# A change to a kernel

A Trainium2 kernel in raw Bass for eight cores. Each change is traced through the code before it is run; then its result is given, and at the end why.

## The inputs

From the reference program:

~~~python
kernel_name = 'mk_seq_postln_d2_jaxref_1024_30f440'
~~~

The reference program's inputs, by name, type and shape, before any split over the cores:

~~~text
L0_attn_x: float32 [8, 2048, 1024]
L0_attn_Wi: float32 [128, 1024]
L0_attn_bi: float32 [128]
L0_attn_Ws: float32 [128, 1024]
L0_attn_bs: float32 [128]
L0_attn_Wo: float32 [1024, 128]
L0_attn_bo: float32 [1024]
L0_attn_A: float32 [128, 128]
L0_attn_B: float32 [128, 128]
L0_attn_C: float32 [128, 128]
L0_ffn_gate_w: float32 [8, 1024]
L0_ffn_gate_b: float32 [8]
L0_ffn_w1: float32 [8, 1024, 4096]
L0_ffn_b1: float32 [8, 4096]
L0_ffn_w2: float32 [8, 4096, 1024]
L0_ffn_b2: float32 [8, 1024]
L1_attn_Wk: float32 [1024, 1024]
L1_attn_Wq: float32 [1024, 1024]
L1_attn_Wv: float32 [1024, 1024]
L1_attn_Wu: float32 [1024, 1024]
L1_attn_kln_w: float32 [64]
L1_attn_kln_b: float32 [64]
L1_attn_qln_w: float32 [64]
L1_attn_qln_b: float32 [64]
L1_ffn_W_r: float32 [1024, 1024]
L1_ffn_W_k: float32 [1024, 1024]
L1_ffn_W_v: float32 [1024, 1024]
L1_ffn_mu_r: float32 [1024]
L1_ffn_mu_k: float32 [1024]
~~~

## The kernel

This version passes the check below. Parts that the changes do not touch are left out, as marked.

~~~python
import contextlib
import numpy as np
import concourse.bass as bass
import concourse.mybir as mybir
from concourse.bass_utils import run_bass_kernel_spmd
F32 = mybir.dt.float32
BF16 = mybir.dt.bfloat16
U32 = mybir.dt.uint32
AF = mybir.ActivationFunctionType
ALU = mybir.AluOpType
AX = mybir.AxisListType
T = 2048
D = 1024
NE = 8
CAP = 640
HALF = CAP // 2
XTRA = T - CAP
ROWS = NE * T
MAIN = NE * CAP
NTILE = T // 128
EPS = 1e-5
LIM = 40.0
SEG = 64
NSEG = T // SEG
TOL = 2.0 ** -6
HELD = ("dma_start", "indirect_dma_start", "dma_start_transpose")
ENGS = ("tensor", "scalar", "vector", "sync", "gpsimd")
def build():
    nc = bass.Bass("TRN2", target_bir_lowering=False)
    def din(name, shape, dtype=F32):
        return nc.dram_tensor(name, list(shape), dtype, kind="ExternalInput").ap()
    def scratch(name, shape, dtype):
        return nc.dram_tensor(name, list(shape), dtype, kind="Internal").ap()
# ... lines 34 to 40 left out
    cp_d = din("cp", [128, 24])
    cb_d = din("cb", [128, 640], BF16)
    lnrow_d = din("lnrow", [1, 256])
    w1_d = din("w1", [NE, 16, 128, 2048])
# ... lines 45 to 49 left out
    out_d = nc.dram_tensor("out", [T, D], F32, kind="ExternalOutput").ap()
    x1_d = scratch("x1s", [T, D], F32)
    x2_d = scratch("x2s", [T, D], F32)
    xg_d = scratch("xgs", [ROWS, D], BF16)
    yb_d = scratch("ybs", [ROWS, D], F32)
    wc_d = scratch("wcs", [2, D, D], BF16)
    rc_d = scratch("rcs", [16, T], F32)
    lo_d = scratch("los", [1, T], F32)
# ... lines 58 to 61 left out
    def place(name, shape, dtype, off):
        per = int(np.prod(shape[1:])) * mybir.dt.size(dtype)
        assert off + per <= 212832, (name, off, per)
        return nc.alloc_sbuf_tensor_at(name, list(shape), dtype, offset=base + off)[:]
    O1, O2, OH, OX, OY, OB, OM = 0, 65536, 131072, 172032, 192512, 200704, 208896
    W1 = place("W1", [128, 16, 8, 256], BF16, O1)
    W2 = place("W2", [128, 32, D], BF16, O2)
    hT = place("hT", [128, 32, CAP], BF16, OH)
    xgT = [place(f"xgT{i}", [128, 8, CAP], BF16, OX + i * 10240) for i in range(2)]
    yst = [place(f"yst{i}", [128, D], F32, OY + i * 4096) for i in range(2)]
    b2r = place("b2r", [128, D], F32, OB)
    cf = place("cf", [128, 310], F32, OM)
    cb = place("cb", [128, 384], BF16, OM + 1280)
    LG = place("LG", [128, NTILE, NE], F32, OM + 2048)
# ... lines 76 to 79 left out
    MX = place("MX", [128, NTILE], F32, OM + 3200)
# ... lines 81 to 85 left out
    bi, bs = cf[:, 0:1], cf[:, 1:2]
    qlw, qlb, klw, klb = (cf[:, i:i + 1] for i in (2, 3, 4, 5))
    mur, muk = cf[:, 6:14], cf[:, 14:22]
    b1c = cf[:, 22:278]
# ... lines 90 to 95 left out
    OF = OH + 32768
# ... lines 97 to 108 left out
    AT = place("AT", [128, 128], BF16, OY + 6144)
    BT = place("BT", [128, 128], BF16, OY + 6400)
    CN = place("CN", [128, 128], BF16, OY + 6656)
# ... lines 112 to 152 left out
    ps = nc.psum_tensor("ps", [128, 8, 512], F32).__enter__()[:]
# ... lines 154 to 157 left out
    seen = {e: {} for e in ENGS}
    own = {"tensor": "p", "scalar": "a", "vector": "v", "gpsimd": "g"}
    def E(eng, method, *args, w=(), s=None, n=1, **kw):
        need = []
        for tok in w:
            if tok is None:
                continue
            sn, v = tok
            if seen[eng].get(sn, 0) < v:
                seen[eng][sn] = v
                need.append(tok)
        if s is not None:
            s = side[0] + s
            cnt[s] = cnt.get(s, 0) + n
        into[eng].append((method, args, kw, need, s, n))
        return (s, cnt[s]) if s is not None else None
    def DV(method, *args, w=(), **kw):
        return E("vector", method, *args, w=w, s="v", **kw)
    def AC(method, *args, w=(), **kw):
        return E("scalar", method, *args, w=w, s="a", **kw)
    def GP(method, *args, w=(), **kw):
        return E("gpsimd", method, *args, w=w, s="g", **kw)
    def MM(*args, w=(), inc=False, s="p", **kw):
        in_array[0] = None
        return E("tensor", "matmul", *args, w=w, s=(s if inc else None), skip_group_check=True, **kw)
    in_array = [None]
    def hold(name, weights):
        if in_array[0] != name:
            E("tensor", "ldweights", weights)
            in_array[0] = name
    def held(out, weights, rhs, w, s):
        return E("tensor", "held_", out, weights, rhs, w=w, s=s)
    def DMA(eng, sem, out, in_, w=(), **kw):
        return E(eng, "dma_start", out=out, in_=in_, w=w, s=sem, n=16, **kw)
    def V(s):
        return (side[0] + s, cnt.get(side[0] + s, 0))
    @contextlib.contextmanager
    def only_if(flag_ap, tok, name):
        before = tuple((k, v) for k, v in cnt.items() if k[0] != "~")
# ... lines 197 to 212 left out
    def chain():
        last = [None]
        def X(eng, method, *args, **kw):
            dma = method in HELD
            last[0] = E(eng, method, *args, w=(last[0],), s="d" + eng[:2] if dma else own[eng], n=16 if dma else 1,
                        **kw)
        return X
# ... lines 220 to 233 left out
    for nt in range(4):
# ... lines 235 to 237 left out
        if nt == 0:
            t_cb = DMA("sync", "lcb", cb, cb_d[:, 0:384])
            DMA("sync", "lw3", CNf, CN_d)
            DMA("sync", "lw3", WoF, WoT_d)
            t_lw3f = V("lw3")
            t_ln = DMA("sync", "ll", lnr, lnrow_d)
    def in_tile(d, i):
        return d[i * 128:(i + 1) * 128, :]
# ... lines 246 to 264 left out
    def cast_x(nt):
        cast[nt, 0] = DV("tensor_copy", xTb[nt][:, 0:4, :], xTf[nt][:, 0:4, :], w=(t_xf[nt, 0],))
        cast[nt, 2] = GP("tensor_copy", xTb[nt][:, 6:8, :], xTf[nt][:, 6:8, :], w=(t_xf[nt, 1],))
        cast[nt, 1] = DV("tensor_copy", xTb[nt][:, 4:6, :], xTf[nt][:, 4:6, :], w=(t_xf[nt, 1],))
    def xb(nt, k):
        return cast[nt, 0 if k < 4 else 1 if k < 6 else 2]
# ... lines 271 to 276 left out
    def sp_mm(nt, k):
        def f():
            st["sp", nt] = MM(ps[:, 4, :], WsB[:, k, :], xTb[nt][:, k, :], start=(k == 0), stop=(k == 7),
                              w=(t_lw2, xb(nt, k), st.get(("spe", nt - 1))), inc=(k == 7))
        return f
    def sp_ev(nt):
        def f():
            lo = nt * 512
            t0 = DV("tensor_scalar", spf[:, lo:lo + 512], ps[:, 4, :], bs, None, ALU.add,
                    w=(st["sp", nt], t_bib, t_lc))
            st["spe", nt] = DV("tensor_copy", spb[:, lo:lo + 512], spf[:, lo:lo + 512], w=(t0,))
        return f
    def c_mm(S, nt, k, bank, name, free=None):
        def f():
            b = ps[:, bank, :]
            lo = nt * 512
            last = 10 if nt == 0 and name != "c1" else 9
            if k < 8:
                t = MM(b, BWi[:, k, :], xTb[nt][:, k, :], start=(k == 0), stop=False, w=(t_bwi, xb(nt, k), free))
            elif k == 8:
                t = MM(b, BT, bib, start=False, stop=False, w=(t_bib,))
            elif k == 9 and nt == 0:
                t = MM(b[:, NSEG:512], AT, spb[:, 0:512 - NSEG], start=False, stop=True, w=(st["spe", 0], t_lw2),
                       inc=(k == last))
# ... lines 301 to 315 left out
    def load_w1(e, c, w=()):
        t_w1[e, c] = DMA("gpsimd", f"w1{c}", W1[:, c].rearrange("p k h -> p (k h)"), w1_d[e, c], w=w)
    def load_w2(e, c, w=()):
        t_w2[e, c] = DMA("gpsimd", f"w2{c}", W2[:, 2 * c:2 * c + 2].rearrange("p k o -> p (k o)"), w2_d[e, c], w=w)
    def bound():
        for j in range(4):
            op = ALU.max if j % 2 == 0 else ALU.add
            t = DV("tensor_reduce", lns[:, j:j + 1], lnr[:, j * 64:(j + 1) * 64], AX.X, op,
                   apply_absolute_value=True, w=(t_ln,))
        t = DV("scalar_tensor_tensor", lns[:, 4:5], lns[:, 0:1], 8.0, lns[:, 1:2], ALU.mult, ALU.add, w=(t,))
        t = DV("scalar_tensor_tensor", lns[:, 5:6], lns[:, 2:3], 8.0, lns[:, 3:4], ALU.mult, ALU.add, w=(t,))
        t = DV("tensor_tensor", lns[:, 6:7], lns[:, 4:5], lns[:, 5:6], ALU.mult, w=(t,))
        t = DV("tensor_scalar", lns[:, 7:8], lns[:, 6:7], 8.0 * LIM, None, ALU.is_gt, w=(t,))
        st["fl2"] = DV("tensor_copy", flag[0:1, 1:2], lns[:, 7:8], w=(t,))
    def three(dst, src, n, t, shape):
        r = [x[:, 0:n].rearrange("p (c e) -> p c e", e=NE) if shape else x[:, 0:n] for x in g24]
        t = DV("tensor_copy", dst(0), src, w=(t,))
        t = DV("tensor_tensor", r[0], src, dst(0), ALU.subtract, w=(t,))
        t = DV("tensor_copy", dst(1), r[0], w=(t,))
        t = DV("tensor_tensor", r[1], r[0], dst(1), ALU.subtract, w=(t,))
        return DV("tensor_copy", dst(2), r[1], w=(t,))
    def cast_o():
        st["cn"] = DV("tensor_copy", CN, CNf, w=(t_lw3f,))
        st["wo"] = GP("tensor_copy", WoB, WoF, w=(t_lw3f,))
        st["g3"] = three(lambda r: gw3[:, :, r, :], gwT, 64, t_lc, True)
    def woc():
        for j in range(2):
            t = MM(ps[:, 6 + j, :], CN, WoB[:, j * 512:(j + 1) * 512], start=True, stop=True,
                   w=(st["cn"], st["wo"], t_bwi), inc=(j == 1))
        st["woc"] = DV("tensor_copy", WoC, ps[:, 6:8, :], w=(t,))
    def woc_t():
        for c in range(8):
            t = MM(ps[:, 6 + c // 4, (c % 4) * 128:(c % 4 + 1) * 128], WoB[:, c * 128:(c + 1) * 128], CN, start=True,
                   stop=True, w=(st["woc"],), inc=(c == 7))
        st["wct"] = DV("tensor_copy", WoCT, ps[:, 6:8, :], w=(t,))
# ... lines 351 to 364 left out
    def at(t, f):
        sched.setdefault(t, []).append(f)
    def spread(items, t0, t1):
        for j, f in enumerate(items):
            at(t0 + (t1 - t0) * j // len(items), f)
    for nt in range(1, 4):
# ... lines 371 to 386 left out
    for n in range(47, 128):
        if late and not (n >= 70 and (n - 70) % 10 < 4):
            at(n, late.pop(0))
    def post(S, nx):
        def load_x(i, tok=None):
            S["lx", i] = DMA("sync", f"lt{i % nx}", xt[i % nx], in_tile(x_d, i), w=(tok,))
        def store_x(i):
            S["x1s", i] = DMA("sync", f"sx{i % nx}", in_tile(x1_d, i), xt[i % nx], w=(S["x1", i],))
        def tile_z(i, after, act):
            b = 0 if after and i % 2 else 2
            sl = slice(i * 128, (i + 1) * 128)
            z = xt[i % nx]
            def mm(j, k):
                def f():
                    if j == 0 and k == 0:
                        S["st", i] = DV("tensor_tensor", stb[:, sl], tanh[:, sl], spf[:, sl], ALU.add,
                                        w=(S["h", i], st["spe", 3]))
                    if k == 0:
                        MM(ps[:, b + j, :], stb[:, sl], WoC[:, j * 512:(j + 1) * 512], start=True, stop=False,
                           w=(S["st", i], st["woc"], S.get(("zf", b)), S["h", 15] if after else None))
                    else:
                        S["zm", i] = MM(ps[:, b + j, :], ones_b[0:3, :], b3[:, j * 512:(j + 1) * 512], start=False,
                                        stop=True, w=(st["b3"], st["b30"], t_cb), inc=(j == 1))
                return f
# ... lines 411 to 424 left out
            def root(t, s):
                t = DV("tensor_scalar", ve[:, i:i + 1], mv[:, i, 1:2], s, EPS, ALU.mult, ALU.add, w=(t,))
                S["rs", i] = GP("tensor_tensor", rs[:, i:i + 1], ve[:, i:i + 1], mhalf[:, 0:1], ALU.pow, w=(t, t_mh))
            if act:
                S["root", i] = lambda: root(S["sq", i], 1.0 / D)
            return [mm(0, 0), mm(0, 1), mm(1, 0), mm(1, 1)], add
        def tile_all(i, act=False):
            mms, add = tile_z(i, True, act)
            for f in mms:
                f()
            add()
        def tile_n(i, act):
# ... lines 437 to 440 left out
            if act:
                t = DV("scalar_tensor_tensor", nmr[:, i:i + 1], mv[:, i, 0:1], -1.0, rs[:, i:i + 1], ALU.mult,
                       ALU.mult, w=(S["rs", i],))
                S["x1b", i] = AC("activation", o, z, AF.Identity, bias=nmr[:, i:i + 1], scale=rs[:, i:i + 1],
                                 w=(t, sc))
                S["x1", i] = AC("activation", z, z, AF.Identity, bias=nmr[:, i:i + 1], scale=rs[:, i:i + 1],
                                w=(S["x1b", i],))
            else:
                S["x1", i] = DV("tensor_scalar", z, z, mv[:, i, 0:1], rs[:, i:i + 1], ALU.subtract, ALU.mult,
                                w=(S["rs", i],))
                S["x1b", i] = DV("tensor_copy", o, z, w=(S["x1", i], sc))
            store_x(i)
            if i + nx < NTILE:
                S["lx", i + nx] = DMA("sync", f"lt{i % nx}", z, in_tile(x_d, i + nx), w=(S["x1s", i], S["x1b", i]))
        def gate_x(nt):
            for k in range(8):
                t = MM(ps[0:8, 4 + nt % 2, :], gwT[:, k, :], xTf[nt][:, k, :], start=(k == 0), stop=(k == 7),
                       w=(S.get(("xf", nt)), S.get(("xg", nt - 2)), t_lc, st["sg"], S["h", 15]), inc=(k == 7))
            S["xgm", nt] = t
            S["xg", nt] = AC("activation", xgE[nt % 2], ps[0:8, 4 + nt % 2, :], AF.Identity, bias=boG,
                             w=(t, S.get(("xt", nt - 2))))
        def gate_y(nt):
            bank = 6 + nt % 2
            for i in range(4):
                b = ps[:, bank, i * NE:(i + 1) * NE]
                for r in range(3):
                    MM(b, stb[:, (4 * nt + i) * 128:(4 * nt + i + 1) * 128], G3[:, r, :], start=(r == 0), stop=False,
                       w=(st["G3"], S["st", 4 * nt + 3], S["h", 15], S.get(("rf", nt - 2)), S.get("ff")))
                t = MM(b, xgE[nt % 2][:, i * 128:(i + 1) * 128], I8, start=False, stop=True, w=(S["xg", nt], t_lc),
                       inc=(i == 3))
            S["lg", nt] = S["xt", nt] = t
# ... lines 472 to 479 left out
            def ex(x):
                return x.unsqueeze(2).broadcast_to([128, n, NE])
            def al(x):
                return x.unsqueeze(1).broadcast_to([128, n, NE])
# ... lines 484 to 519 left out
        def scatter(i):
            for k in range(2):
                S["sc", i] = E("gpsimd", "indirect_dma_start", out=xg_d,
                               out_offset=bass.IndirectOffsetOnAxis(ap=posU[:, i, k:k + 1], axis=0),
                               in_=x1b[i % 12], in_offset=None, w=(S["pos"], S["x1b", i], t_zf), s=f"sc{i // 4}", n=16)
            if i % 4 == 3:
                S["scg", i // 4] = S["sc", i]
# ... lines 527 to 568 left out
    for n in range(128):
# ... lines 570 to 585 left out
        t = E("scalar", "activation", dst, o, AF.Tanh, w=w, s="ac")
        if sweep and s_ % 4 == 3:
            st["h", s_ // 4] = t
        for f in sched.pop(n, ()):
# ... lines 590 to 617 left out
    with only_if(flag[0:1, 2:3], st["fl3"], "s"):
        in_array[0] = None
        S = {}
        for nt in range(4):
# ... lines 622 to 639 left out
        for nt in range(4):
# ... lines 641 to 646 left out
            route(nt)
            for i in range(4 * nt, 4 * nt + 4):
                scatter(i)
        ends()
        for c in range(8):
            DMA("gpsimd", "w2", W2[:, 2 * c:2 * c + 2].rearrange("p k o -> p (k o)"), w2_d[0, c], w=(V("p"),))
        in_array[0] = None
    t_scat = tuple(st["scg", g] for g in range(4))
    t_x1all = tuple(st["x1s", i] for i in range(10, NTILE))
    t_vscan, t_pscan, t_gscan, t_ascan = V("v"), V("p"), V("g"), V("a")
    t_gate, t_fl, t_pos = st["gate"], st["fl"], st["posn"]
    tk = {("a", 0): t_vscan, ("a", 2): t_ascan, ("y", 4): t_gate}
    def mlp(e, row0, nst, xsrc, tx, tk, t_w1, t_w2):
        n = nst * 128
        hw = n // 2 if n > 512 else n
        nh = n // hw
        for hb in range(32):
            bk = 2 * (hb % 2)
            for k in range(8):
                for h in range(nh):
                    tk["m1", e, hb] = MM(ps[:, bk + h, 0:hw], W1[:, hb // 2, k, (hb % 2) * 128:(hb % 2 + 1) * 128],
                                         xsrc[:, k, h * hw:(h + 1) * hw], start=(k == 0), stop=(k == 7),
                                         w=(tx, t_w1[e, hb // 2], tk.get(("a", bk))),
                                         inc=(k == 7 and h == nh - 1))
            tk["a", bk] = tk["h", hb] = AC(
                "activation", hT[:, hb, 0:n].rearrange("p (h c) -> p h c", h=nh), ps[:, bk:bk + nh, 0:hw], AF.Relu,
                bias=b1c[:, e * 32 + hb:e * 32 + hb + 1], w=(tk["m1", e, hb], t_vscan, t_pscan, t_gscan, t_gate) + t_x1all)
            yield ("m1", hb)
        for s in range(nst):
            bk = 4 + 2 * (s % 2)
            for kb in range(32):
                for h in range(2):
                    t = MM(ps[:, bk + h, :], hT[:, kb, s * 128:(s + 1) * 128], W2[:, kb, h * 512:(h + 1) * 512],
                           start=(kb == 0), stop=(kb == 31),
                           w=(tk["h", kb], t_w2[e, kb // 2], tk.get(("y", bk))),
                           inc=(h == 1 and (kb == 31 or (s == nst - 1 and kb % 2 == 1))))
                if s == nst - 1 and kb % 2 == 1:
                    tk["m2", e, kb // 2] = t
                    yield ("m2", kb // 2)
            yb = yst[s % 2]
            tk["y", bk] = DV("tensor_tensor", yb, ps[:, bk:bk + 2, :], b2r, ALU.add,
                             w=(t, tk["b2", e], tk.get(("ys", s % 2))))
            tk["yv", e] = tk["y", bk]
            tk["ys", s % 2] = DMA("sync", f"sy{s % 2}", yb_d[row0 + s * 128:row0 + (s + 1) * 128, :], yb,
                                  w=(tk["y", bk],))
            yield ("y", s)
    def load_b2(e, w=()):
        tk["b2", e] = DMA("sync", "b2", b2r, b2_d[e:e + 1, :].partition_broadcast(128), w=w)
    x1p = x1_d.rearrange("(s k) d -> k s d", k=NSEG)
    def load_xg(e, w=()):
        tk["xg", e] = E("sync", "dma_start_transpose", out=xgT[e % 2], in_=xg_d[e * CAP:(e + 1) * CAP, :],
                        w=w + t_scat + (t_vscan, t_gscan, t_gate), s=f"xg{e % 2}", n=16)
    load_xg(0, w=t_x1all)
    for c in range(4, 16):
        load_w1(0, c, w=t_x1all + (t_vscan, t_gscan, tk["xg", 0]) + t_scat)
    for c in range(8, 16):
        load_w2(0, c, w=(t_pscan, tk["xg", 0]))
    load_b2(0, w=(t_vscan, t_gate, t_pscan, t_ascan) + t_x1all)
    tk["ys", 0] = t_zf
    with only_if(flag[0:1, 0:1], t_fl, "x"):
        X = chain()
        rest = xg_d[MAIN:ROWS, :].rearrange("(a p r) d -> a p (r d)", p=128, r=2)
        fill = hT[:, 0:4, :].rearrange("p a b -> p (a b)")[:, 0:2048]
        X("vector", "memset", fill, 0.0)
        for i in range(NE * XTRA // 256):
            X("sync", "dma_start", out=rest[i], in_=fill)
        row = hT[:, 0:2, :].rearrange("p a b -> p (a b)")[:, 0:D]
        for i in range(NTILE):
            for h in range(2):
                X("gpsimd", "dma_start", out=row[64 * h:64 * h + 64, :], in_=x1p[2 * i + h])
            for k in range(2):
                X("gpsimd", "indirect_dma_start", out=xg_d,
                  out_offset=bass.IndirectOffsetOnAxis(ap=posN[:, i, k:k + 1], axis=0), in_=row, in_offset=None)
        t_sc = V("dgp")
        tx, xw1, xw2 = {}, {}, {}
        for e in range(NE):
            free = (V("p"), V("a"), V("v"), t_sc)
            for c in range(16):
                xw1[e, c] = DMA("gpsimd", "w1", W1[:, c].rearrange("p k h -> p (k h)"), w1_d[e, c], w=free)
                xw2[e, c] = DMA("gpsimd", "w1", W2[:, 2 * c:2 * c + 2].rearrange("p k o -> p (k o)"), w2_d[e, c],
                                w=free)
            for c in range(16):
                xw1[e, c] = xw2[e, c] = V("w1")
            tx["b2", e] = DMA("sync", "b2", b2r, b2_d[e:e + 1, :].partition_broadcast(128), w=free)
            for r0 in range(0, XTRA, CAP):
                n = min(CAP, XTRA - r0)
                row0 = MAIN + e * XTRA + r0
                t = E("sync", "dma_start_transpose", out=xgT[0][:, :, 0:n], in_=xg_d[row0:row0 + n, :],
                      w=(V("p"), t_sc), s="xg", n=16)
                for _ in mlp(e, row0, n // 128, xgT[0], t, tx, xw1, xw2):
                    pass
        free = (V("p"), V("a"), V("v"))
        for c in range(16):
            DMA("gpsimd", "w1", W1[:, c].rearrange("p k h -> p (k h)"), w1_d[0, c], w=free)
            DMA("gpsimd", "w1", W2[:, 2 * c:2 * c + 2].rearrange("p k o -> p (k o)"), w2_d[0, c], w=free)
        DMA("sync", "b2", b2r, b2_d[0:1, :].partition_broadcast(128), w=free)
        E("sync", "dma_start_transpose", out=xgT[0], in_=xg_d[0:CAP, :], w=free, s="xg", n=16)
    def center_load(j):
        m, k, h = j // 16, j // 2 % 8, j % 2
        src = (WqT_d, WkT_d)[m]
        st["wl", j] = DMA("sync", "wl", wqf, src[k * 128:(k + 1) * 128, h * 512:(h + 1) * 512],
                          w=(st.get(("wc", j - 1)), t_vscan, t_gate, t_pscan))
    def center_run(j):
        m, k, h = j // 16, j // 2 % 8, j % 2
        v = wqf.rearrange("p (h s) -> p h s", s=64)
        t = DV("tensor_reduce", wsum, v, AX.X, ALU.add, w=(st["wl", j], st.get(("wc", j - 1))))
        t = DV("tensor_scalar", wsum, wsum, 1.0 / 64, None, ALU.mult, w=(t,))
        t = DV("tensor_tensor", wqc.rearrange("p (h s) -> p h s", s=64), v,
               wsum.unsqueeze(2).broadcast_to([128, 8, 64]), ALU.subtract, w=(t, st.get(("ws", j - 1))))
        st["wc", j] = t
        st["ws", j] = DMA("sync", "ws", wc_d[m, k * 128:(k + 1) * 128, h * 512:(h + 1) * 512], wqc, w=(t,))
    for e in range(NE):
        if e + 1 < NE:
            load_xg(e + 1, w=(tk.get(("m1", e - 1, 31)),))
        for ev, j in mlp(e, e * CAP, CAP // 128, xgT[e % 2], tk["xg", e], tk, t_w1, t_w2):
            if ev == "y":
                if j > 0:
                    center_run(4 * e + j - 1)
                if j < 4:
                    center_load(4 * e + j)
                elif e + 1 < NE:
                    load_b2(e + 1, w=(tk["yv", e],))
            if ev == "m1" and j % 2 == 1 and e + 1 < NE:
                load_w1(e + 1, j // 2, w=(tk["m1", e, j],))
            if ev == "m2" and e + 1 < NE:
                load_w2(e + 1, j, w=(tk["m2", e, j],))
    WvS = place("WvS", [128, 8, D], BF16, 0)
    WqS = place("WqS", [128, 8, D], BF16, 16384)
    WkS = place("WkS", [128, 8, D], BF16, 32768)
    CH = (49152, 57344, OB, OY)
    x2T = [place(f"x2T{i}", [128, 8, 512], BF16, CH[i]) for i in range(4)]
    QT = [place(f"QT{g}", [128, T], BF16, O2 + g * 4096) for g in range(8)]
    KT = [place(f"KT{g}", [128, T], BF16, O2 + 32768 + g * 4096) for g in range(8)]
    Vg = place("Vg", [128, NTILE, 8, 192], BF16, OH)
    x1c = [place(f"x1c{i}", [128, D], F32, O2 + 32768 + i * 4096) for i in range(3)]
    yA = [place(f"yA{i}", [128, D], F32, O2 + 45056 + i * 4096) for i in range(3)]
    yB = [place(f"yB{i}", [128, D], F32, O2 + 57344 + i * 4096) for i in range(2)]
    OR = OH + 49152
    rsd = [place(f"rsd{i}", [128, 512], F32, OR + i * 2048) for i in range(2)]
    x2b = [place(f"x2b{i}", [128, D], BF16, OR + 4096 + i * 2048) for i in range(2)]
    sq = [place(f"sq{i}", [128, 512], BF16, OR + 8192 + i * 1024) for i in range(2)]
    cb2 = place("cb2", [128, 256], BF16, OR + 10240)
    maskB, blk = cb2[:, 0:128], cb2[:, 128:256]
    OL = OM + 3712
    lst = [place(f"lst{i}", [128, 2, 6], F32, OL + i * 64) for i in range(2)]
    lsm = [place(f"lsm{i}", [128, 4], F32, OL + 128 + i * 32) for i in range(2)]
    l1 = {}
    nln = [0]
    def ln_stats(z, w):
        j = nln[0] % 2
        nln[0] += 1
        b, m = lst[j], lsm[j]
        DV("bn_stats", b[:, 0, :], z[:, 0:512], w=(w, l1.get(("ln", j))))
        t = DV("bn_stats", b[:, 1, :], z[:, 512:1024])
        t = DV("bn_aggr", m[:, 0:2], b, w=(t,))
        t2 = DV("tensor_scalar", m[:, 2:3], m[:, 1:2], EPS, None, ALU.add, w=(t,))
        t3 = GP("tensor_tensor", m[:, 3:4], m[:, 2:3], mhalf[:, 0:1], ALU.pow, w=(t2,))
        return m[:, 0:1], m[:, 3:4], t3, j
    t_m1 = tk["m1", NE - 1, 31]
    t_m2 = tk["m2", NE - 1, 15]
    t_y = (tk["ys", 0], tk["ys", 1])
    t_yv = tk["yv", NE - 1]
    t_wv = DMA("gpsimd", "wv", WvS, WvT_d.rearrange("(c p) m -> p c m", p=128), w=(t_m1,))
    t_wc = (st["ws", 31],)
    t_wq = DMA("sync", "wq", WqS, wc_d[0].rearrange("(c p) m -> p c m", p=128), w=(t_m1,) + t_wc)
    t_wk = DMA("sync", "wk", WkS, wc_d[1].rearrange("(c p) m -> p c m", p=128), w=(t_m1,) + t_wc)
    t_cb2 = DMA("sync", "cb2", cb2, cb_d[:, 384:640], w=(t_m2,))
    t_one = GP("memset", Vg[:, :, :, 64:128], 1.0, w=(t_m2,))
    def fetch(i):
        DMAi = i % 3
        for h in range(2):
            l1["x1", i] = DMA("sync", f"cx{DMAi}", x1c[DMAi][64 * h:64 * h + 64, :], x1p[2 * i + h],
                              w=(t_m2, l1.get(("x2s", i - 3)), l1.get(("x2b", i - 3))) + t_x1all)
        l1["y", i, 0] = ("cya%d" % (i % 3), 16 * (i // 3 + 1))
        l1["y", i, 1] = ("cyb%d" % (i % 2), 16 * (i // 2 + 1))
        both = []
        for rows in (ROWS, MAIN):
            both.append([dict(out=dst, out_offset=None, in_=yb_d[0:rows, :],
                              in_offset=bass.IndirectOffsetOnAxis(ap=posN[:, i, k:k + 1], axis=0), sem=l1["y", i, k])
                         for k, dst in enumerate((yA[i % 3], yB[i % 2]))])
        E("gpsimd", "gather_", flag[0:1, 0:1], both,
          w=(t_m2, l1.get(("z", i - 3)), l1.get(("z", i - 2)), t_fl, t_pos) + t_y)
    def combine(i):
        z = x1c[i % 3]
        t = DV("scalar_tensor_tensor", z, yA[i % 3], gateN[:, i, 0:1], z, ALU.mult, ALU.add,
               w=(l1["x1", i], l1["y", i, 0], t_pos))
        t = l1["z", i] = DV("scalar_tensor_tensor", z, yB[i % 2], gateN[:, i, 1:2], z, ALU.mult, ALU.add,
                            w=(t, l1["y", i, 1]))
        mu, rs_, t, j = ln_stats(z, t)
        t = DV("tensor_scalar", z, z, mu, rs_, ALU.subtract, ALU.mult, w=(t,))
        l1["ln", j] = t
        l1["x2s", i] = DMA("sync", f"sx2{i % 3}", x2_d[i * 128:(i + 1) * 128, :], z, w=(t,))
        l1["x2b", i] = AC("activation", x2b[i % 2], z, AF.Copy, w=(t, l1.get(("tr", i - 2)), t_yv, t_m2))
    def transp(i, src, dst, key):
        pb = ps[:, 6 + i % 2, :].bitcast(BF16)
        for c in range(8):
            t = E("tensor", "transpose", pb[:, c * 128:(c + 1) * 128], src[:, c * 128:(c + 1) * 128], ident,
                  w=(l1[key, i], l1.get(("te", i - 2)), t_yv), s="p" if c == 7 else None)
        l1["tr", i] = t
        l1["te", i] = AC("activation", dst, pb.rearrange("p (c q) -> p c q", c=8), AF.Copy, w=(t,))
    def v_tile(i):
        for j in range(2):
            for k in range(8):
                t = MM(ps[:, 4 + j, :], x2T[i // 4][:, k, (i % 4) * 128:(i % 4 + 1) * 128],
                       WvS[:, k, j * 512:(j + 1) * 512], start=(k == 0), stop=(k == 7),
                       w=(l1["te", i], t_wv, l1.get(("ve", i - 1)), t_yv), inc=(j == 1 and k == 7))
        l1["ve", i] = AC("activation", Vg[:, i].rearrange("p g (j s) -> p g j s", j=3)[:, :, 0:3:2, :],
                         ps[:, 4:6, :].rearrange("p b (g j s) -> p (b g) j s", j=2, s=64), AF.Copy, w=(t,))
    nu = [0]
    pend = []
    def qk_tail(u, dst, wS, bS, tfree):
        b, m = u % 2, u % 3
        t = MM(ps[:, 3, :], blk, sq[b], start=True, stop=True, w=(l1["sq", u], t_cb2, l1.get(("qn", u - 1))),
               inc=True)
        t = l1["qn", u] = AC("activation", rsd[b], ps[:, 3, :], AF.Ln, bias=epsc, w=(t, l1.get(("qs", u - 2))))
        t = l1["qe", u] = AC("activation", rsd[b], rsd[b], AF.Exp, scale=-0.5, w=(t,))
        t = DV("scalar_tensor_tensor", dst, ps[:, m, :], wS, rsd[b], ALU.mult, ALU.mult,
               w=(t, l1["sq", u]) + tfree)
        l1["qs", u] = t
        l1["q", u] = DV("tensor_scalar", dst, dst, bS, None, ALU.add, w=(t,))
    def qk_unit(W, tw, g, nt, dst, wS, bS, tfree=()):
        u = nu[0]
        nu[0] += 1
        b, m = u % 2, u % 3
        for k in range(8):
            if k == 4 and pend:
                qk_tail(*pend.pop())
            t = MM(ps[:, m, :], W[:, k, g * 128:(g + 1) * 128], x2T[nt][:, k, :], start=(k == 0), stop=(k == 7),
                   w=(tw, l1["te", 4 * nt + 3], l1.get(("qs", u - 3)), tk["a", 0], tk["a", 2]), inc=(k == 7))
        l1["sq", u] = AC("activation", sq[b], ps[:, m, :], AF.Square, w=(t,))
        pend.append((u, dst[:, nt * 512:(nt + 1) * 512], wS, bS, tfree))
    def front(i):
        combine(i)
        if i + 2 < NTILE:
            fetch(i + 2)
    def back(i):
        transp(i, x2b[i % 2], x2T[i // 4][:, :, (i % 4) * 128:(i % 4 + 1) * 128], "x2b")
        v_tile(i)
    for i in range(2):
        fetch(i)
    front(0)
    for i in range(4):
        front(i + 1)
        back(i)
    for nt in range(4):
        for j in range(4):
            i = 4 * nt + 4 + j
            if i + 1 < NTILE:
                front(i + 1)
            for g in (2 * j, 2 * j + 1):
                qk_unit(WqS, t_wq, g, nt, QT[g], qlw, qlb)
            if i < NTILE:
                back(i)
    t_x2s = tuple(l1["x2s", i] for i in (13, 14, 15))
    for g in range(8):
        for nt in range(4):
            qk_unit(WkS, t_wk, g, nt, KT[g], klw, klb, t_x2s)
    qk_tail(*pend.pop())
    t_qk = l1["q", nu[0] - 1]
    t_pqk = V("p")
    t_comb = (V("v"), l1["ve", NTILE - 1])
    PT = [place(f"PT{i}", [128, 1024], BF16, i * 2048) for i in range(4)]
    stg = [place(f"stg{i}", [128, T], F32, 8192 + i * 8192) for i in range(2)]
    recB = [place(f"recB{i}", [128, T], F32, 24576 + i * 8192) for i in range(2)]
    sumC = [place(f"sumC{i}", [128, 16], F32, OM + 2048 + i * 64) for i in range(2)]
    rC = [place(f"rC{i}", [128, 16], F32, OM + 2176 + i * 64) for i in range(2)]
    qz = [place(f"qz{i}", [128, T], BF16, (40960, 45056, OR, OR + 4096)[i]) for i in range(4)]
    aoT = [place(f"aoT{g}", [128, T], BF16, CH[g // 2] + (g % 2) * 4096) for g in range(8)]
    with only_if(flag[0:1, 1:2], st["fl2"], "z"):
        X = chain()
        big = place("big", [128, T], BF16, 0)
        negm = place("negm", [128, 128], BF16, 41472)
        mtmp = place("mtmp", [128, 128], F32, 41728)
        mcol = place("mcol", [128, NTILE], F32, 42240)
        mone = place("mone", [128, 2], F32, 42304)
        m2 = place("m2", [2, 128], BF16, 42368)
        mrow = place("mrow", [2, T], F32, 24576)
        mhi = place("mhi", [2, T], BF16, 32768)
        X("vector", "tensor_scalar", negm, maskB, 1.0, 1e30, ALU.subtract, ALU.mult)
        X("vector", "memset", m2, 1.0)
        for h in range(16):
            g, odd = h // 2, h % 2
            p0 = 64 * odd
            hs = slice(p0, p0 + 64)
            for qt in range(NTILE):
                qs = slice(qt * 128, (qt + 1) * 128)
                for j in range(qt // 4 + 1):
                    hi = min((j + 1) * 512, (qt + 1) * 128)
                    X("tensor", "matmul", ps[:, j, 0:hi - j * 512], QT[g][hs, qs], KT[g][hs, j * 512:hi], start=True,
                      stop=True, skip_group_check=True)
                flat = ps[:, 0:4, :].rearrange("p b c -> p (b c)")
                X("vector", "scalar_tensor_tensor", mtmp, Lst, -1e30, flat[:, qs], ALU.mult, ALU.add)
                X("vector", "reduce_max", mcol[:, qt:qt + 1], mtmp, AX.X)
                if qt:
                    X("vector", "reduce_max", mone[:, 0:1], flat[:, 0:qt * 128], AX.X)
                    X("vector", "tensor_tensor", mcol[:, qt:qt + 1], mcol[:, qt:qt + 1], mone[:, 0:1], ALU.max)
            X("vector", "tensor_scalar", mcol, mcol, -1.0, None, ALU.mult)
            X("sync", "dma_start", out=rc_d[h].rearrange("(j p) -> p j", p=128), in_=mcol,
              allow_slow_non_contiguous=True)
            X("sync", "dma_start", out=mrow, in_=rc_d[h:h + 1, :].partition_broadcast(2))
            X("vector", "tensor_copy", mhi, mrow)
            X("vector", "tensor_tensor", mrow, mrow, mhi, ALU.subtract)
            X("sync", "dma_start", out=lo_d, in_=mrow[0:1, :])
            X("gpsimd", "dma_start", out=mhi[1:2, :], in_=lo_d)
            for kt in range(NTILE):
                k0 = kt * 128
                js = range(kt // 4, 4)
                for j in js:
                    lo = max(k0, j * 512)
                    o = ps[:, j, lo - j * 512:512]
                    X("tensor", "matmul", o, KT[g][hs, k0:k0 + 128], QT[g][hs, lo:(j + 1) * 512], start=True,
                      stop=False, skip_group_check=True)
                    if j == kt // 4:
                        X("tensor", "matmul", ps[:, j, k0 - j * 512:k0 - j * 512 + 128], ident, negm, start=False,
                          stop=False, skip_group_check=True)
                    X("tensor", "matmul", o, m2, mhi[:, lo:(j + 1) * 512], start=False, stop=True,
                      skip_group_check=True)
                X("scalar", "activation", big[:, k0:T], flat[:, k0:T], AF.Exp, scale=0.125)
                for j in js:
                    lo = max(k0, j * 512)
                    X("tensor", "matmul", ps[:, 4 + j, lo - j * 512:512], Vg[:, kt, g, 64 * odd:64 * odd + 128],
                      big[:, lo:(j + 1) * 512], start=(kt == 0), stop=(kt == 4 * j + 3), skip_group_check=True)
            r = 0 if odd else 64
            X("vector", "tensor_copy", stg[0], ps[:, 4:8, :])
            X("sync", "dma_start", out=sumC[0], in_=stg[0][r:r + 1, :])
            X("vector", "reciprocal", rC[0], sumC[0])
            X("sync", "dma_start", out=rc_d[h].rearrange("(p j) -> p j", j=16), in_=rC[0])
            X("sync", "dma_start", out=recB[0][hs, :], in_=rc_d[h:h + 1, :].partition_broadcast(64))
            X("vector", "tensor_tensor", aoT[g][hs, :], stg[0][hs, :], recB[0][hs, :], ALU.mult)
        for g in range(8):
            X("sync", "dma_start", out=ao_d[g], in_=aoT[g])
            X("vector", "memset", QT[g], 0.0)
    at1 = {}
    steps = []
    for h in range(16):
        for half in range(2):
            for kt in range(8 * (half + 1)):
                steps.append((h, half, kt))
    later = {}
    t_qz = GP("memset", qz[0][64:128, :], 0.0, w=(t_qk, t_pqk, l1["qe", nu[0] - 1]))
    t_qz = GP("memset", qz[1][0:64, :], 0.0)
    t_qz = GP("memset", qz[2][64:128, :], 0.0)
    t_qz = GP("memset", qz[3][0:64, :], 0.0)
    def pad_q(h):
        hs = slice(64 * (h % 2), 64 * (h % 2) + 64)
        at1["qz", h] = GP("tensor_copy", qz[h % 4][hs, :], QT[h // 2][hs, :],
                          w=(t_qk, t_pqk, l1["qe", nu[0] - 1], at1.get(("sl", h - 4))))
    def s_mm(i):
        h, half, kt = steps[i]
        g, p0 = h // 2, 64 * (h % 2)
        c0 = max(half * 1024, kt * 128)
        sl = i % 2
        for j in (2 * half, 2 * half + 1):
            lo = max(c0, j * 512)
            hi = (j + 1) * 512
            if lo < hi:
                t = MM(ps[:, 2 * sl + j - 2 * half, lo - j * 512:512], KT[g][:, kt * 128:(kt + 1) * 128],
                       qz[h % 4][:, lo:hi], start=True, stop=True,
                       w=(t_qk, at1["qz", h], t_qz, at1.get(("ex", i - 2)), l1["qe", nu[0] - 1]),
                       inc=(j == 2 * half + 1))
        o = c0 - half * 1024
        at1["s", i] = at1["sl", h] = t
        at1["ex", i] = AC("activation", PT[i % 4][:, o:1024],
                          ps[:, 2 * sl:2 * sl + 2, :].rearrange("p b c -> p (b c)")[:, o:1024], AF.Exp, scale=0.125,
                          w=(t, at1.get(("av", i - 4)), t_pqk))
        if kt * 128 >= half * 1024:
            at1["mk", i] = DV("tensor_tensor", PT[i % 4][:, o:o + 128], PT[i % 4][:, o:o + 128], maskB, ALU.mult,
                              w=(at1["ex", i],))
    def av_mm(i):
        h, half, kt = steps[i]
        g, odd = h // 2, h % 2
        un = 2 * h + half
        c0 = max(half * 1024, kt * 128)
        js = [j for j in (2 * half, 2 * half + 1) if c0 < (j + 1) * 512]
        for j in reversed(js):
            lo = max(c0, j * 512)
            t = MM(ps[:, 4 + 2 * (un % 2) + j - 2 * half, lo - j * 512:512], Vg[:, kt, g, 64 * odd:64 * odd + 128],
                   PT[i % 4][:, lo - half * 1024:(j + 1) * 512 - half * 1024], start=(kt == 0), stop=(kt == 4 * j + 3),
                   w=(at1["ex", i], at1.get(("mk", i)) if c0 >= j * 512 else None, at1.get(("ev", un - 2)),
                      l1["te", NTILE - 1], l1["te", NTILE - 2], t_one) + t_comb, inc=(j == js[0]))
        at1["av", i] = t
        if kt == 8 * (half + 1) - 1:
            at1["ev", un] = DV("tensor_copy", stg[h % 2][:, half * 1024:(half + 1) * 1024],
                               ps[:, 4 + 2 * (un % 2):6 + 2 * (un % 2), :].rearrange("p b c -> p (b c)"),
                               w=(t, at1.get(("ao", h - 2)), t_pqk))
            if half == 1:
                r = 0 if odd else 64
                at1["d1", h] = DMA("sync", f"d1{h % 2}", sumC[h % 2], stg[h % 2][r:r + 1, :],
                                   w=(at1["ev", un], at1.get(("rc", h - 2)), t_pqk))
                later.setdefault(i + 6, []).append(lambda: av_rec(h))
                later.setdefault(i + 14, []).append(lambda: av_norm(h))
    def av_rec(h):
        t = at1["rc", h] = DV("reciprocal", rC[h % 2], sumC[h % 2], w=(at1["d1", h], at1.get(("d2", h - 2))))
        at1["d2", h] = DMA("sync", f"d2{h % 2}", rc_d[h].rearrange("(p j) -> p j", j=16), rC[h % 2], w=(t,))
        p0 = 64 * (h % 2)
        at1["d3", h] = DMA("sync", f"d3{h % 2}", recB[h % 2][p0:p0 + 64, :], rc_d[h:h + 1, :].partition_broadcast(64),
                           w=(at1["d2", h], at1.get(("ao", h - 2))))
    def av_norm(h):
        p0 = 64 * (h % 2)
        at1["ao", h] = (DV if h == 15 else GP)("tensor_tensor", aoT[h // 2][p0:p0 + 64, :], stg[h % 2][p0:p0 + 64, :],
                          recB[h % 2][p0:p0 + 64, :], ALU.mult, w=(at1["d3", h],))
    Wu = place("Wu", [128, 8, D], BF16, O2)
    Wkf = place("Wkf", [128, 8, D], BF16, O2 + 16384)
    Wr = place("Wr", [128, 8, D], BF16, O2 + 32768)
    Wvf = place("Wvf", [128, 8, D], BF16, O2 + 49152)
    ns = len(steps)
    for h in range(3):
        pad_q(h)
    for i in range(ns + 2):
        if i < ns:
            h, half, kt = steps[i]
            if half == 0 and kt == 4 and h + 3 < 16:
                pad_q(h + 3)
            s_mm(i)
            h, half, kt = steps[i]
            if half == 1 and kt == 15 and h in (7, 15):
                for nm, dst, src in (("fu", Wu, WuT_d), ("fr", Wr, WrT_d)) if h == 7 else (
                        ("fk", Wkf, WkfT_d), ("fv", Wvf, WvfT_d)):
                    l1[nm] = DMA("gpsimd", nm, dst, src.rearrange("(c p) m -> p c m", p=128), w=(at1["s", i],))
        if i > 1:
            av_mm(i - 2)
        for f in later.pop(i, ()):
            f()
    for i in sorted(later):
        for f in later[i]:
            f()
    t_ao = (at1["ao", 13], at1["ao", 14])
    t_ao7 = (at1["ao", 14], at1["ao", 15])
    t_av = at1["av", ns - 1]
    t_ex = at1["ex", ns - 1]
    with only_if(flag[0:1, 1:2], st["fl2"], "zz"):
        X = chain()
        for g in range(8):
            X("sync", "dma_start", out=aoT[g], in_=ao_d[g])
    x3f = [place(f"x3f{i}", [128, D], F32, i * 4096) for i in range(8)]
    xk = place("xk", [128, 8, 512], BF16, 32768)
    ka = place("ka", [128, 8, 512], BF16, 40960)
    x3T = place("x3T", [128, 8, T], BF16, OH)
    xr = place("xr", [128, 8, 512], BF16, OH + 32768)
    x2t = [place(f"x2t{i}", [128, D], F32, OH + 40960 + i * 4096) for i in range(2)]
    x3b = [place(f"x3b{i}", [128, D], BF16, OH + 49152 + i * 2048) for i in range(2)]
    rf = [place(f"rf{i}", [128, D], F32, OH + 53248 + i * 4096) for i in range(2)]
    rl = place("rl", [128, 512], BF16, OM + 2048)
    f = {}
    def x2_fetch(i):
        f["x2", i] = DMA("sync", f"fx{i % 2}", x2t[i % 2], x2_d[i * 128:(i + 1) * 128, :],
                         w=(t_av, l1["x2s", 13], l1["x2s", 14], l1["x2s", 15], f.get(("z3", i - 2))))
    lst = [place(f"lstf{i}", [128, 2, 6], F32, OM + 1536 + i * 64) for i in range(4)]
    lsm = [place(f"lsmf{i}", [128, 4], F32, OM + 1792 + i * 32) for i in range(4)]
    nslot = [0]
    sfree = {0: t_ex, 1: t_ex, 2: (at1["ev", 30], at1["ev", 31])}
    def both(x):
        return x if isinstance(x[0], tuple) else (x,)
    def slot():
        s_ = nslot[0] % 3
        nslot[0] += 1
        return s_
    def ln_rows(z, t_in):
        j = nln[0] % 4
        nln[0] += 1
        b, m = lst[j], lsm[j]
        DV("bn_stats", b[:, 0, :], z[:, 0:512], w=(t_in, f.get(("ln", j)), t_ao7[0], t_ao7[1]))
        t = DV("bn_stats", b[:, 1, :], z[:, 512:1024])
        t = DV("bn_aggr", m[:, 0:2], b, w=(t,))
        t = DV("tensor_scalar", m[:, 2:3], m[:, 1:2], EPS, None, ALU.add, w=(t,))
        t = GP("tensor_tensor", m[:, 3:4], m[:, 2:3], mhalf[:, 0:1], ALU.pow, w=(t,))
        t = DV("scalar_tensor_tensor", m[:, 2:3], m[:, 0:1], -1.0, m[:, 3:4], ALU.mult, ALU.mult, w=(t,))
        return m[:, 3:4], m[:, 2:3], t, j
    wslot = {}
    def wu_mm(i, gs):
        if i not in wslot:
            wslot[i] = slot()
        s_ = wslot[i]
        b = 2 * s_
        for j in range(2):
            for g in gs:
                t = MM(ps[:, b + j, :], aoT[g][:, i * 128:(i + 1) * 128], Wu[:, g, j * 512:(j + 1) * 512],
                       start=(g == 0), stop=(g == 7), w=(t_ao7 if g == 7 else t_ao) + (l1["fu"],) + both(sfree[s_]),
                       inc=(j == 1 and g == 7))
        return t
    def wu_tile(i, t):
# ... lines 1128 to 1139 left out
    def x3_transp(i):
        pb = ps[:, 6 + i % 2, :].bitcast(BF16)
        for c in range(8):
            t = E("tensor", "transpose", pb[:, c * 128:(c + 1) * 128], x3b[i % 2][:, c * 128:(c + 1) * 128], ident,
                  w=(l1["x3b", i], f.get(("te", i - 2)), at1["ev", 31], at1["ev", 30]), s="p" if c == 7 else None)
        f["tr", i] = t
        f["te", i] = AC("activation", x3T[:, :, i * 128:(i + 1) * 128],
                        pb.rearrange("p (c q) -> p c q", c=8), AF.Copy, w=(t, t_av))
    def mix(nt, which, cs=range(8)):
        dst, mu, busy, sub = ((xk, muk, f.get(("km", nt - 1)), DV), (xr, mur, f.get(("rm", nt - 1)), GP))[which]
        lo = nt * 512
        o = 1 if nt == 0 else 0
        for c in cs:
            cur, prv = x3T[:, c, lo + o:lo + 512], x3T[:, c, lo + o - 1:lo + 511]
            t = sub("tensor_tensor", dst[:, c, o:512], cur, prv, ALU.subtract, w=(f["te", 4 * nt + 3], busy, t_av))
            if nt == 0:
                DV("tensor_scalar", dst[:, c, 0:1], x3T[:, c, 0:1], mu[:, c:c + 1], None, ALU.mult,
                   w=(f["te", 4 * nt + 3], t_av))
            f["mx", which, nt, c] = DV("scalar_tensor_tensor", dst[:, c, o:512], dst[:, c, o:512], mu[:, c:c + 1], prv,
                                       ALU.mult, ALU.add, w=(t,))
# ... lines 1160 to 1173 left out
    def rv_tile(i):
        nt, q = i // 4, i % 4
        s_ = slot()
        for j in range(2):
            for c in range(8):
                t = MM(ps[:, 2 * s_ + j, :], xr[:, c, q * 128:(q + 1) * 128], Wr[:, c, j * 512:(j + 1) * 512],
                       start=(c == 0), stop=(c == 7), w=(l1["fr"], f["mx", 1, nt, 7]) + both(sfree[s_]),
                       inc=(j == 1 and c == 7))
        f["rm", nt] = t
        r = rf[i % 2]
        sfree[s_] = t_r = AC("activation", r, ps[:, 2 * s_:2 * s_ + 2, :], AF.Sigmoid, w=(t, f.get(("st", i - 2)), t_av))
        s_ = slot()
        for j in range(2):
            for c in range(8):
                t = MM(ps[:, 2 * s_ + j, :], ka[:, c, q * 128:(q + 1) * 128], Wvf[:, c, j * 512:(j + 1) * 512],
                       start=(c == 0), stop=(c == 7), w=(l1["fv"], f["ka", nt, c]) + both(sfree[s_]),
                       inc=(j == 1 and c == 7))
        f["vm", nt] = t
        sfree[s_] = t = DV("tensor_tensor", r, ps[:, 2 * s_:2 * s_ + 2, :], r, ALU.mult, w=(t, t_r))
        z = x3f[i % 8]
        t = GP("tensor_tensor", z, z, r, ALU.add, w=(t, f["x3", i]))
        sc, sh, t, j = ln_rows(z, t)
        t = f["no", i] = f["ln", j] = AC("activation", r, z, AF.Identity, bias=sh, scale=sc, w=(t,))
# ... lines 1197 to 1209 left out
    for nt in range(4):
# ... lines 1211 to 1224 left out
def realize(nc, ops):
    names = set()
    def named(lst):
        for method, args, kw, need, s, n in lst:
            if s is not None:
                names.add(s)
            if method == "if_":
                named(args[1])
            if method == "gather_":
                names.update(c["sem"][0] for calls in args[1] for c in calls)
    for lst in ops.values():
        named(lst)
    sems = {nm: nc.alloc_semaphore(name="s_" + nm.replace("~", "if_")) for nm in sorted(names)}
    held = {}
    def run(eng, lst):
        for method, args, kw, need, s, n in lst:
# ... lines 1241 to 1266 left out
            else:
                ins = getattr(eng, method)(*args, **kw)
            if need and not plain:
                ins._wait_ge(sems[need[-1][0]], need[-1][1])
            if s is not None:
# ... lines 1272 to 1274 left out
        def _(e):
            run(e, ops["tensor"])
        @block.scalar
        def _(e):
            run(e, ops["scalar"])
        @block.vector
        def _(e):
            run(e, ops["vector"])
        @block.sync
        def _(e):
            run(e, ops["sync"])
        @block.gpsimd
        def _(e):
            run(e, ops["gpsimd"])
    return nc
def _prep(i):
    import ml_dtypes
    bf = ml_dtypes.bfloat16
    C = np.ascontiguousarray
    def A(k):
        return np.asarray(i[k], np.float32)
# ... lines 1296 to 1306 left out
    for j, k in enumerate(("qln_w", "qln_b", "kln_w", "kln_b")):
        cf[:, 2 + j] = np.tile(A("L1_attn_" + k), 2)
# ... lines 1309 to 1354 left out
~~~

## The check

Each version is built for the chip and then run in the instruction-level simulator with its race detector on. The run must end, and the outputs must be finite and agree with the reference within bounds. A version can fail by a data race, a semaphore race, a deadlock, NaN or inf, wrong values, a read of memory that it has not written, or a refusal by the build. The simulator fills memory that was never written with NaN and refuses most reads of bytes that still belong to an earlier tile. The race detector takes semaphore waits and drains, with what follows from them, as order. Queue order serves between TensorE's matmuls and transposes, except in the row-tile case below; on another engine it does not order a compute instruction's write after an earlier compute instruction's read, whatever the distance. It also counts as data races, when nothing orders them, two engines on one PSUM bank and 32-partition quadrant, reads included; two matmuls from different row tiles of one tiling mode into one bank and quadrant; and two Pool instructions in which different Q7 cores both read or both write the same 16 partitions, the cores being counted from each operand's start partition. A wait on an engine's compute instruction covers its earlier compute instructions. Most reads of SBUF or PSUM bytes last written under another tensor's name are refused, padding included.

## Change 1, to the kernel above

~~~diff
--- before.py
+++ after.py
@@ -779,6 +779,7 @@
     KT = [place(f"KT{g}", [128, T], BF16, O2 + 32768 + g * 4096) for g in range(8)]
     Vg = place("Vg", [128, NTILE, 8, 192], BF16, OH)
     x1c = [place(f"x1c{i}", [128, D], F32, O2 + 32768 + i * 4096) for i in range(3)]
+    x1e = [place(f"x1e{i}", [128, D], F32, OX + i * 4096) for i in range(2)]
     yA = [place(f"yA{i}", [128, D], F32, O2 + 45056 + i * 4096) for i in range(3)]
     yB = [place(f"yB{i}", [128, D], F32, O2 + 57344 + i * 4096) for i in range(2)]
     OR = OH + 49152
@@ -808,15 +809,16 @@
     t_yv = tk["yv", NE - 1]
     t_wv = DMA("gpsimd", "wv", WvS, WvT_d.rearrange("(c p) m -> p c m", p=128), w=(t_m1,))
     t_wc = (st["ws", 31],)
-    t_wq = DMA("sync", "wq", WqS, wc_d[0].rearrange("(c p) m -> p c m", p=128), w=(t_m1,) + t_wc)
-    t_wk = DMA("sync", "wk", WkS, wc_d[1].rearrange("(c p) m -> p c m", p=128), w=(t_m1,) + t_wc)
-    t_cb2 = DMA("sync", "cb2", cb2, cb_d[:, 384:640], w=(t_m2,))
-    t_one = GP("memset", Vg[:, :, :, 64:128], 1.0, w=(t_m2,))
-    def fetch(i):
+    def x1_home(i):
+        return x1e[i] if i < 2 else x1c[i % 3]
+    def fetch_x1(i):
         DMAi = i % 3
         for h in range(2):
-            l1["x1", i] = DMA("sync", f"cx{DMAi}", x1c[DMAi][64 * h:64 * h + 64, :], x1p[2 * i + h],
-                              w=(t_m2, l1.get(("x2s", i - 3)), l1.get(("x2b", i - 3))) + t_x1all)
+            l1["x1", i] = DMA("sync", f"cx{DMAi}", x1_home(i)[64 * h:64 * h + 64, :], x1p[2 * i + h],
+                              w=(t_m1 if i < 2 else t_m2, l1.get(("x2s", i - 3)), l1.get(("x2b", i - 3))) + t_x1all)
+    def fetch(i):
+        if i > 2:
+            fetch_x1(i)
         l1["y", i, 0] = ("cya%d" % (i % 3), 16 * (i // 3 + 1))
         l1["y", i, 1] = ("cyb%d" % (i % 2), 16 * (i // 2 + 1))
         both = []
@@ -827,7 +829,7 @@
         E("gpsimd", "gather_", flag[0:1, 0:1], both,
           w=(t_m2, l1.get(("z", i - 3)), l1.get(("z", i - 2)), t_fl, t_pos) + t_y)
     def combine(i):
-        z = x1c[i % 3]
+        z = x1_home(i)
         t = DV("scalar_tensor_tensor", z, yA[i % 3], gateN[:, i, 0:1], z, ALU.mult, ALU.add,
                w=(l1["x1", i], l1["y", i, 0], t_pos))
         t = l1["z", i] = DV("scalar_tensor_tensor", z, yB[i % 2], gateN[:, i, 1:2], z, ALU.mult, ALU.add,
@@ -869,7 +871,7 @@
         nu[0] += 1
         b, m = u % 2, u % 3
         for k in range(8):
-            if k == 4 and pend:
+            if k == 6 and pend:
                 qk_tail(*pend.pop())
             t = MM(ps[:, m, :], W[:, k, g * 128:(g + 1) * 128], x2T[nt][:, k, :], start=(k == 0), stop=(k == 7),
                    w=(tw, l1["te", 4 * nt + 3], l1.get(("qs", u - 3)), tk["a", 0], tk["a", 2]), inc=(k == 7))
@@ -879,24 +881,37 @@
         combine(i)
         if i + 2 < NTILE:
             fetch(i + 2)
-    def back(i):
+    def turn(i):
         transp(i, x2b[i % 2], x2T[i // 4][:, :, (i % 4) * 128:(i % 4 + 1) * 128], "x2b")
-        v_tile(i)
+    for i in range(3):
+        fetch_x1(i)
+    t_wq = DMA("sync", "wq", WqS, wc_d[0].rearrange("(c p) m -> p c m", p=128), w=(t_m1,) + t_wc)
+    t_cb2 = DMA("sync", "cb2", cb2, cb_d[:, 384:640], w=(t_m2,))
     for i in range(2):
         fetch(i)
     front(0)
     for i in range(4):
         front(i + 1)
-        back(i)
+        turn(i)
+        if i > 0:
+            v_tile(i - 1)
     for nt in range(4):
         for j in range(4):
             i = 4 * nt + 4 + j
             if i + 1 < NTILE:
                 front(i + 1)
-            for g in (2 * j, 2 * j + 1):
-                qk_unit(WqS, t_wq, g, nt, QT[g], qlw, qlb)
+            v_last = i - 1
+            qk_unit(WqS, t_wq, 2 * j, nt, QT[2 * j], qlw, qlb)
+            if v_last < NTILE:
+                v_tile(v_last)
             if i < NTILE:
-                back(i)
+                turn(i)
+            qk_unit(WqS, t_wq, 2 * j + 1, nt, QT[2 * j + 1], qlw, qlb)
+            if nt == 0 and j == 0:
+                t_wk = DMA("sync", "wk", WkS, wc_d[1].rearrange("(c p) m -> p c m", p=128), w=(t_m1,) + t_wc)
+            if i == NTILE - 1:
+                t_one = GP("memset", Vg[:, :, :, 64:128], 1.0, w=(t_m2, l1["z", 0], l1["z", 1], l1["x2s", 0],
+                                                                  l1["x2s", 1], l1["x2b", 0], l1["x2b", 1]))
     t_x2s = tuple(l1["x2s", i] for i in (13, 14, 15))
     for g in range(8):
         for nt in range(4):
@@ -983,7 +998,7 @@
             for kt in range(8 * (half + 1)):
                 steps.append((h, half, kt))
     later = {}
-    t_qz = GP("memset", qz[0][64:128, :], 0.0, w=(t_qk, t_pqk, l1["qe", nu[0] - 1]))
+    t_qz = GP("memset", qz[0][64:128, :], 0.0, w=(t_qk, t_pqk, t_one, l1["qe", nu[0] - 1]))
     t_qz = GP("memset", qz[1][0:64, :], 0.0)
     t_qz = GP("memset", qz[2][64:128, :], 0.0)
     t_qz = GP("memset", qz[3][0:64, :], 0.0)
~~~

### Trace

1. The hunks in order.
 - `x1e`: two new F32 [128, 1024] tiles at `OX + i*4096`.
 - Opening: `x1_home`, `fetch_x1` and the shorter `fetch` touch `x1e`, `x1c` and semaphores `cx0..cx2`. The `wq`, `wk`, `cb2` DMAs and the `t_one` memset leave this spot.
 - `combine`: `z` becomes `x1_home(i)`.
 - `qk_unit`: the pending tail is emitted at k == 6 instead of 4 (banks 0-3).
 - `back` becomes `turn`. `v_tile` runs one tile later, between two `qk_unit` calls. `t_wk` is issued at nt 0, j 0; `t_one` at i == 15 with six extra waits.
 - The first `t_qz` memset gains `t_one`.

2. Bytes of `x1e`. OX = 172032, so `x1e0` is 172032..176128 and `x1e1` is 176128..180224. `hT` takes 32·640·2 = 40960 bytes from 131072 and ends at 172032, so it does not overlap. `xgT[0]` is 172032..182272 and does overlap. `Vg` takes 16·8·192·2 = 49152 bytes and ends at 180224, so its last 8192 bytes overlap: tile 13 (171008..174080) in part, tiles 14 and 15 wholly. `rsd` starts at OR = 180224, which is clear.

3. Is `xgT[0]` free when `x1e` is loaded? `fetch_x1(0)` and `(1)` wait for `t_m1`, the last first-layer matmul of expert 7. Expert 7 reads `xgT[1]`; `xgT[0]` was last read by expert 6, earlier on the tensor queue. The `load_xg(6)` write was awaited by expert 6's matmuls through `tx`. A wait on an engine's compute instruction covers its earlier compute instructions, so both hazards close. The overflow branch's uses of `xgT[0]` precede the main expert loop.

4. Is `x1c` still guarded? `fetch_x1(2)` writes `x1c[2]` inside the `W2` area and takes `t_m2`. `fetch_x1(3)` is the first user of `x1c[0]`; its tuple also has `t_m2`, which sync has already waited for. `fetch_x1(5)` reuses `x1c[2]` after `x2s(2)` and `x2b(2)`. That holds.

5. Semaphore `cx0`: i = 0 issues two DMAs, total 32, and `combine(0)` waits for 32. The i = 3 pair goes to 64 and is issued only after `x2s(0)`, which follows vector work that waited for 32. No increment can fill another's wait. `fetch(i)` skips `fetch_x1` for i ≤ 2, and the new loop issues 0, 1, 2 once each, so the counts agree.

6. Who reads `x1e` before it is written? `combine(0)` waits for `l1["x1", 0]`, covering both 64-row halves, so all 128 partitions of 4096 bytes are written under that name. All later uses of `z` (`ln_stats`, the store, the ScalarE copy) take the same variable. No stale name is read.

7. Does `v_tile(13)` overwrite `x1e0` while something still reads it? Its ScalarE write waits for its own last matmul, which follows `te(13)`, the transpose, `x2b(13)` and vector work of `combine(13)`. The store `x2s(0)`: `fetch_x1(3)` waits for it on sync, `combine(3)` waits for that load, and vector work then leads to `x2b(13)`. `x2s(1)` runs likewise through `fetch_x1(4)` and `combine(4)`. The ScalarE reads `x2b(0)` and `x2b(1)` are awaited by `transp(0)` and `transp(1)` on TensorE, whose later work the write awaits. This closes by semaphore chain rather than by ScalarE queue order.

8. The `t_one` memset writes columns 64:128 of every `Vg` tile, including bytes of `x1e`. It waits for `z`, `x2s`, `x2b` of 0 and 1, and `t_m2`. The normalising vector write of `z` is covered because `x2s` waits for it. `v_tile` writes columns 0:64 and 128:192 only (`0:3:2`), so the two writers share no byte. All of `Vg` is thus rewritten under its own name before reading. `i == NTILE - 1` is met once, at nt 2, j 3.

9. Readers of the ones: `av_mm` has `t_one` in its wait. The rare branch "z" also reads `Vg`; the body of `only_if` is left out, but `t_one` is emitted ahead of it and `before` snapshots the counters.

10. Pool neighbours. The first qz memset starts at partition 64, while `t_one` starts at 0, so different Q7 cores serve the same partitions. The Trainium skill's GPSIMD page says consecutive Pool instructions do not order the cores, but the added `t_one` wait does. Vector-statistics `pow` operations before `t_one` start at partition 0, so cores match; `front(15)` was emitted at i = 14.

11. Loop order. First loop: turn 0; turn 1, v 0; turn 2, v 1; turn 3, v 2. Then i = 4 gives v 3, turn 4; i = 15 gives v 14, turn 15; i = 16 gives v 15; i = 17 on gives none. All sixteen value tiles run once. `x2b(5)` at i = 4 needs `tr(3)`, already emitted; `x2b(2)` needs `tr(0)`, likewise. `qk_unit` at nt = 1 needs `te(7)`, emitted at i = 7; nt = 3 needs `te(15)`, emitted at i = 15.

12. PSUM. Transposes use banks 6 and 7 behind `te(i-2)`. `v_tile` uses 4 and 5 behind `ve(i-1)`. Query units use u % 3 behind `qs(u-3)`, and the tail uses 3 behind `qn(u-1)`. With the tail at k = 6, unit u still emits the tail of u-1 before its own end, so at k = 0 of unit u the tail of u-3 was emitted during u-2. Interleaved groups are in different banks, so `start` clears nothing of another's.

13. Can the reordering deadlock? Every token is created before the instruction that waits for it, including `t_wk`, defined at nt 0, j 0 before the key units. The preset `l1["y"]` tokens come from gathers emitted before their `combine`. Queue order is therefore consistent with all waits. `t_wq` waits for `ws` 31, emitted in expert 7. Moving `cb2` after `fetch_x1` keeps its `t_m2`.

14. Later reuse. `PT`, `stg` and `qz` wait for `t_pqk`, taken after all value and key matmuls; `t_comb` includes `ve(15)`. `KT` keeps `t_x2s`. Nothing removed carried a wait that another line relied on: gathers on Pool still name `t_m2` themselves.

15. Weighing. No place was followed to a failure. The riskiest new access is the late writing of `Vg` tiles 13 to 15 and the ones over `x1e`; the waits in `fetch_x1(3)` and `(4)` and the six extra waits on `t_one` close it. A pass is forecast.

Verdict before the run: it passes the check (chance of passing: 89 in 100).

### Result

The version passed the check.

## Why change 1 passed

A near version failed with a data race:

~~~text
RaceCondition: Serialization hazard (Pool instruction with Q7 core 4 writing SBUF partitions 64-79 then Pool instruction with Q7 core 0 writing SBUF partitions 64-79): the earlier instruction is Pool instruction #365 and engine Pool is only synchronized with Pool instructions through #364 when the current instruction issues; two Q7 cores both reading, or both writing, the same 16 SBUF partitions at the same time can corrupt data and hang the Pool engine (seen on trn2 hardware). Make the Pool engine wait for the earlier instruction's completion before it issues the current one.
Earlier instruction:
[cut]
~~~

From that version to this one:

~~~diff
--- before.py
+++ after.py
@@ -999,5 +999,5 @@
                 steps.append((h, half, kt))
     later = {}
-    t_qz = GP("memset", qz[0][64:128, :], 0.0, w=(t_qk, t_pqk, l1["qe", nu[0] - 1]))
+    t_qz = GP("memset", qz[0][64:128, :], 0.0, w=(t_qk, t_pqk, t_one, l1["qe", nu[0] - 1]))
     t_qz = GP("memset", qz[1][0:64, :], 0.0)
     t_qz = GP("memset", qz[2][64:128, :], 0.0)
~~~

The easiest place to break is the Pool queue where `t_one` moved. The memset `Vg[:, :, :, 64:128]` starts at partition 0, so core 4 writes partitions 64-79. The next Pool compute instruction, `qz[0][64:128, :]`, starts at partition 64, so core 0 writes those partitions. The deciding rule is the check's, repeated by the message: two Q7 cores may not write the same 16 partitions unordered. The Trainium skill's GPSIMD page agrees that queue order does not hold the cores back.

The new wait list `w=(t_qk, t_pqk, t_one, l1["qe", nu[0] - 1])` closes it. Without `t_one`, the near version reported core 4 then core 0 on 64-79, ordered only through #364 while the earlier write is #365. The printed part of the message names no lines. Likely #365 is the `t_one` memset and #364 the `pow` of `combine(15)`, which `t_qk` covers through the vector work.

Before the change `t_one` was issued ahead of all those `pow` operations, so the wait that reached the last `pow` also covered it.

The other risk, `x1e` under `Vg`, is held by the six extra waits on `t_one` and by `x2s` waits in `fetch_x1(3)` and `fetch_x1(4)`. The simulator pass settles nothing about a chip run.

The trace in hindsight. Step 10 decided it: it paired the partition-0 memset with the partition-64 memset and closed it with `t_one`, which the near version's message confirms by removal. Step 15 ranked the `Vg` overlap over `x1e` as riskiest; both risks were closed in the steps, and the near run failed at the place of step 10. Step 9 rests partly on the body of `only_if`, which is left out. The result settles the bytes shared by `x1e`, `Vg` and `xgT[0]` (172032..180224), the `cx` counts and the reordered PSUM groups for the run that was simulated. If the rare branches were not taken there, their reads are not run.

To carry over. When a Pool memset is moved later, look at the next Pool compute instruction: if it writes the same partitions from another start partition, a wait or an explicit drain must order it after the moved instruction, since waits that used to cover the moved instruction may now stop one short.
